# A change to a kernel

A Trainium2 kernel in raw Bass. Each change is traced through the code before it is run; then its result is given, and at the end why.

## The inputs

From the reference program:

~~~python
kernel_name = 'mk_flamingo_gated_d4_seqx_r8_c030b7'
~~~

The reference program's inputs, by name, type and shape:

~~~text
x: float32 [4, 256, 256]
ctx_512: float32 [4, 256, 64]
g_xattn: float32 [4]
g_ffn: float32 [4]
L0_xattn_W_k: float32 [64, 64]
L0_xattn_b_k: float32 [64]
L0_xattn_ln_gamma: float32 [256]
L0_xattn_ln_beta: float32 [256]
L0_ffn_gate_w: float32 [256, 8]
L0_ffn_gate_b: float32 [8]
L0_ffn_expert_w: float32 [8, 256, 256]
L0_ffn_expert_b: float32 [8, 256]
L1_xattn_Wq: float32 [256, 256]
L1_xattn_Wkv_expand: float32 [512, 64]
L1_xattn_Wout: float32 [256, 256]
L1_ffn_w_gate: float32 [1024, 256]
L1_ffn_w_up: float32 [1024, 256]
L1_ffn_w_down: float32 [256, 1024]
L2_xattn_Wq: float32 [64, 64]
L2_xattn_Wk: float32 [64, 64]
L2_xattn_gamma_raw: float32 []
L2_ffn_w12: float32 [8, 256, 256]
L2_ffn_w3: float32 [8, 256, 128]
L2_ffn_router_w: float32 [8, 256]
L2_ffn_expert_bias: float32 [8]
L2_ffn_sw1: float32 [1024, 256]
L2_ffn_sw2: float32 [1024, 256]
L2_ffn_sw3: float32 [256, 1024]
L3_ffn_W_router: float32 [8, 256]
L3_ffn_W_sgate: float32 [1, 256]
L3_ffn_Ws_gate_up: float32 [256, 1408]
L3_ffn_Ws_down: float32 [704, 256]
L3_ffn_We_gate_up: float32 [8, 256, 352]
L3_ffn_We_down: float32 [8, 176, 256]
~~~

## The kernel

This version passes the check below. Parts that the changes do not touch are left out, as marked.

~~~python
from contextlib import ExitStack
import concourse.bass as bass
from concourse import mybir
F32 = mybir.dt.float32
BF16 = mybir.dt.bfloat16
U32 = mybir.dt.uint32
ALU = mybir.AluOpType
ACT = mybir.ActivationFunctionType
X = mybir.AxisListType.X
P = 128
B, S, D, C = 4, 256, 256, 64
T = S // P
DC = D // P
W = T * D
E = 8
H_FFN = 1024
HC = H_FFN // P
# ... lines 18 to 28 left out
TURNS = B // 2
assert TURNS == 2
BANK = 512
ROUND = 1.5 * 2.0 ** 23
QB = 128.0
# ... lines 34 to 36 left out
class Signal:
    def __init__(self, sem, per=1, credit=0):
        self.sem, self.per, self.credit = sem, per, credit
    def count(self, n, k=None):
        return n * self.per + (self.per if k is None else k) + self.credit
# ... lines 42 to 70 left out
def flamingo_gated(nc, x, ctx_512, g_xattn, g_ffn, W_k0, b_k0, ln_gamma, ln_beta, gate_w, gate_b, expert_w, expert_b,
                   Wq1, Wkv1, Wout1, w_gate, w_up, w_down, Wq2, Wk2, gamma_raw, w12, w3, router_w, expert_bias,
                   sw1, sw2, sw3, W_router, W_sgate, Ws_gate_up, Ws_down, We_gate_up, We_down, consts, out):
    with ExitStack() as ctx:
# ... lines 75 to 87 left out
        small = Space(sb("small", [P, 1600]))
# ... lines 89 to 105 left out
        wgT, wuT = sp0.take(DC * H_FFN, BF16), sp0.take(DC * H_FFN, BF16)
# ... lines 107 to 122 left out
        sw1T, sw2T, sw3T = sp2.take(DC * H_FFN), sp2.take(DC * H_FFN), sp2.take(HC * D)
# ... lines 124 to 132 left out
        c1, c2, c3, c4 = ([small.take(T) for _ in range(2)] for _ in range(4))
# ... lines 134 to 146 left out
                                                    (T * 2 * NH1, BF16), (S, BF16, 2 * NH1), (T * NH1,))
        sph = Space(shared)
        qs1 = [sph.take(T * NH1 * K1, BF16) for _ in range(2)]
        ks1 = [sph.take(T * NH1 * (K1 + 2), BF16) for _ in range(2)]
        rest1 = [late[:, k * W:(k + 1) * W] for k in range(2)]
        sp1 = Space(late, 2 * W + 4 * C)
        vpad1 = [sp1.take(T * NH1 * M1) for _ in range(2)]
        xoT1 = [sp1.take(W) for _ in range(2)]
        pexp1 = [late[:, 12288 - (k + 1) * 768:12288 - k * 768] for k in range(2)]
        _, qT3, kT3, vpad3, nmax3, sh3, shT3, rec3 = carve(base, (NH3 // 2 * S, BF16), (KV3 * S, BF16),
                                                           (T * KV3 * M3 + M3,), (T * NH3,), (T * 2 * NH3, BF16),
                                                           (S, BF16, 2 * NH3), (T * NH3,))
        sph = Space(shared)
        qs3 = [sph.take(T * NH3 * 64, BF16) for _ in range(2)]
        ks3 = [sph.take(T * KV3 * P, BF16) for _ in range(2)]
        sp3 = Space(late)
        rest3 = [sp3.take(W) for _ in range(2)]
        pexp3 = [sp3.take(2 * BANK) for _ in range(2)]
        oT13 = [arena[s][:, base[0]:base[0] + 2 * BANK] for s in range(2)]
        _, xq, ha, hb, yqT = carve((2 * W,), (W, BF16), (T * H_FFN,), (T * H_FFN,), (T * H_FFN, BF16))
        sph = Space(shared)
        sg1 = [sph.take(BANK) for _ in range(4)]
        bfly, yqb = sph.take(H_FFN), [sph.take(T * H_FFN, BF16) for _ in range(2)]
        xqT = [sph.take(W, BF16) for _ in range(2)]
        _, hsT2, hrT2 = carve(base, (HC * S,), (T * E * P,))
        sph = Space(shared)
        sg2 = [sph.take(S) for _ in range(4)]
        hr2 = [sph.take(E * H_R2) for _ in range(T)]
        _, hsT3, hrT3 = carve(base, (SC3 * S,), (T * RC3 * P,))
        sph = Space(shared)
        sg3 = [sph.take(S) for _ in range(4)]
        hr3 = [sph.take(E * H_R3) for _ in range(T)]
        ld = {n: sem("ld_" + n) for n in ("x", "ctx", "con", "cols", "ex", "bias", "l1a", "l1f", "sw12", "sw3",
                                          "w12", "w3", "l3")}
        stored = sem("stored")
        const_ready, gates_ready, bias_ready = sem("const_ready"), sem("gates_ready"), sem("bias_ready")
        tanh_ready, egam_ready, wsum_ready, tern_ready = (sem("tanh_ready"), sem("egam_ready"), sem("wsum_ready"),
                                                          sem("tern_ready"))
        bank_drained = [sem(f"bank{k}_drained") for k in range(8)]
        filled = {g: sem("filled_" + g) for g in "ABC"}
        def sig(name, per=1, credit=0):
            return Signal(sem(name), per, credit)
        normed = {l: k * B for k, l in enumerate(("l0x", "l0f", "l1x", "l1f", "l2f", "l3x", "l3f"))}
        xn_ready = sig("xn_ready")
        cx_ready = {l: sig(f"{l}_cx_ready") for l in ("l0x", "l0f", "l1x", "l3x")}
        l0_z_ready, l0_e_ready = sig("l0_z_ready"), sig("l0_e_ready")
        l0_pick_ready, rexp_free = sig("l0_pick_ready"), sig("rexp_free", T, 2)
        aa_ready, sim1_ready = sig("aa_ready"), sig("sim1_ready")
        q1_ready, k1_ready = ({l: sig(f"{l}_{n}") for l in ("l1x", "l3x")}
                              for n in ("q1_ready", "k1_ready"))
        qparts_ready, kparts_ready = ({l: sig(f"{l}_{n}") for l in ("l1x", "l3x")}
                                      for n in ("qparts_ready", "kparts_ready"))
        vpad_ready, pads_ready = sem("vpad_ready"), sem("pads_ready")
        shift_ready = {l: sig(f"{l}_shift_ready") for l in ("l1x", "l3x")}
# ... lines 201 to 207 stand in the diff
        with_credit = (rexp_free, pv_done["l1x"], pv_done["l3x"])
        counts, drains, loop_start = {g: 0 for g in "ABCV"}, [1] * 8, {}
        def plan(loop, turns, **groups):
            loop_start[loop] = list(drains)
            made = {}
            for g, (firsts, wide, keys) in groups.items():
                made[g] = Fills(filled.get(g), counts[g], [psum[:, k * BANK:(k + wide) * BANK] for k in firsts],
                                [bank_drained[k] for k in firsts], [drains[k] for k in firsts], keys, turns)
                counts[g] += turns * len(keys)
                for j in range(len(keys)):
                    drains[firsts[j % len(firsts)]] += turns
            return made
        def streams(*stages):
            return [(k[0], s, *k[1:]) for stage in stages for s in range(2) for k in stage]
        pl = {}
        pl["prep0"] = plan("prep0", 1, A=([0, 1, 2], 1, [("w64",), ("xT", 0), ("xT", 1)]))
        pl["l0x"] = plan("l0x", TURNS, A=([0, 1, 2, 3, 4], 1, streams([("cT",)], [("kv",)], [("oT",)], [("sim",)], [("xT",)])))
        pl["l0f"] = plan("l0f", TURNS,
                         A=([6, 7], 1, streams([("gate",)], [("xT",)])),
                         B=([0, 1, 2, 3], 1, streams([("ex", t, k) for t in range(T) for k in range(E // 2)])),
                         C=([4, 5], 1, streams([("cT",)], [("qk",)], [("sim",)]) + [("AT", 0), ("AT", 1)]))
        pl["prep1"] = plan("prep1", 1, A=([0, 1, 2, 3], 1, [("wq",), ("wkv",), ("wout",)]))
        pl["l1x"] = plan("l1x", TURNS,
                         A=([4, 5], 1, streams([("cT",)],
                                               [("qsT", k) for k in range(4)] + [("ksT", k) for k in range(4)]
                                               + [("max", k) for k in range(12)] + [("shT",)])
                            + [("tok", 0, 0), ("tok", 0, 1), ("oT", 0), ("out", 0), ("xT", 0), ("xT", 1),
                               ("tok", 1, 0), ("tok", 1, 1), ("oT", 1), ("out", 1), ("AT", 0), ("AT", 1)]),
                         B=([0, 2], 2, streams([("q",), ("kv",)], [("sc", k) for k in range(NH1 // 2)])),
                         V=([6], 2, streams([("pv",)])))
        pl["prep1b"] = plan("prep1b", 1, A=([0, 1, 2, 3], 1, [("tern", w, k) for w in range(3) for k in range(2)]))
        pl["prep2a"] = plan("prep2a", 1, A=([0, 1, 2, 3], 1, [("sw", w, k) for w in range(3) for k in range(4)]))
        pl["l1f"] = plan("l1f", TURNS,
                         A=([6, 7], 1, streams([("qT",)], [("xT",)], [("yT", 0), ("yT", 1)], [("dn",)])),
                         B=([0, 1, 2, 3], 1, streams([(w, t, h) for t in range(T) for h in range(2) for w in "gu"])),
                         C=([4, 5], 1, streams([("hT", t, h) for t in range(T) for h in range(2)],
                                               [("had", t, h) for t in range(T) for h in range(2)])))
        pl["prep2b"] = plan("prep2b", 1, A=([0, 1, 2, 3], 1, [("w12", k) for k in range(8)] + [("w3", k) for k in range(4)]
                                           + [("r",)]))
        pl["l2f"] = plan("l2f", TURNS,
                         A=([6, 7], 1, streams([("gate",)]) + [("hrT", 0, t, k) for t in range(T) for k in range(2)]
                            + [("dn", 0), ("xT", 0), ("xT", 1)] + [("hrT", 1, t, k) for t in range(T) for k in range(2)]
                            + [("dn", 1)]),
                         B=([0, 1, 2, 3], 1, streams([("sh", j) for j in range(HC)]
                                                     + [("ro", t, k) for t in range(T) for k in range(E // 2)])))
        pl["l3x"] = plan("l3x", TURNS,
                         A=([4, 5], 1, streams([("qsT", k) for k in range(4)] + [("ksT", k) for k in range(2)]
                                               + [("max", k) for k in range(32)] + [("shT",)])),
                         B=([0, 2], 2, [("sc", 0, k) for k in range(NH3 // 2)] + [("tok", 0)] + [("sc", 1, k) for k in range(2)]
                            + [("xT", 0), ("xT", 1)] + [("sc", 1, k) for k in range(2, NH3 // 2)] + [("tok", 1)]),
                         V=([6], 2, streams([("pv",)])))
        pl["l3f"] = plan("l3f", TURNS,
                         A=([6, 7], 1, streams([("gate",)]) + [("hrT", 0, t, k) for t in range(T) for k in range(3)]
# ... lines 261 to 268 left out
        def own_instruction(eng):
            eng.sem_inc(waits_passed, 1)
        block = ctx.enter_context(nc.Block())
        @block.sync
        def _(sp):
            def load(dst, src, name):
                sp.dma_start(dst, src).then_inc(ld[name], 16)
# ... lines 276 to 298 left out
            load(q3d(raw_f1[2], T, H_FFN), w_down.rearrange("(o p) i -> p o i", p=P), "l1f")
# ... lines 300 to 305 left out
            load(q3d(raw_sw[2], T, H_FFN), sw3.rearrange("(o p) i -> p o i", p=P), "sw3")
            f = pl["l1x"]["A"]
            with sp.Fori(0, TURNS) as i:
# ... lines 309 to 324 left out
            load(q3d(ws_dn, SC3, D)[0:H_S3 - (SC3 - 1) * P, SC3 - 1], Ws_down[(SC3 - 1) * P:H_S3, :], "l3")
            for c in range(DC):
                load(q3d(we_gu, DC, E, 2 * H_R3)[:, c], We_gate_up.rearrange("e (c p) h -> c p e h", p=P)[c], "l3")
            load(q3d(we_dn, RC3, D), We_down.rearrange("e i o -> (e i) o").rearrange("(j p) o -> p j o", p=P), "l3")
            f = pl["l3x"]["A"]
            with sp.Fori(0, TURNS) as i:
                for s in range(2):
                    sp.wait_ge(f.drained(("shT", s)), f.read(i, ("shT", s)))
                    for r in range(2):
                        for par in range(2):
                            row, src = 64 * par + K3 + r, (2 * r + par) * (NH3 // 2)
                            sp.dma_start(qT3[s][row:row + 1, :], shT3[s][src:src + NH3 // 2, :])\
                              .then_inc(shift_in["l3x"].sem, 16)
            out_v = out.rearrange("b (t p) d -> b p t d", p=P)
            with sp.Fori(0, TURNS) as i:
                for s in range(2):
                    n = 2 * i + s
                    sp.wait_ge(x_done.sem, x_done.count(n))
                    sp.dma_start(out_v[n], q3d(xs[:, n, :], T, D)).then_inc(stored, 16)
            sp.wait_ge(stored, 16 * B)
        @block.gpsimd
        def _(pool):
            for signal in with_credit:
                pool.sem_inc(signal.sem, signal.credit)
            for k in range(8):
                pool.sem_inc(bank_drained[k], 1)
            pool.memset(onesb, 1.0)
            pool.wait_ge(ld["con"], 16)
            pool.tensor_copy(identb, ident)
            pool.tensor_copy(conb[:, P:3 * P], con[:, 2 * P:4 * P])
            pool.drain().then_inc(const_ready, 1)
            pool.wait_ge(wsum_ready, 1)
            pool.partition_all_reduce(wmean, wsum, P, bass.bass_isa.ReduceOp.add).then_inc(wsum_ready, 1)
            pool.wait_ge(wsum_ready, 3)
            for w in range(3):
                pool.tensor_scalar(raw_f1[w], raw_f1[w], wscale[:, w:w + 1], ROUND, ALU.mult, ALU.add)
            pool.drain()
            for w in range(3):
                pool.tensor_scalar(raw_f1[w], raw_f1[w], -ROUND, 1.0, ALU.add, ALU.mult)
            pool.drain()
            for w in range(3):
                last = pool.tensor_scalar(tern[w], raw_f1[w], 1.0, -1.0, ALU.min, ALU.max)
            last.then_inc(tern_ready, 1)
            pool.drain()
            for s in range(2):
                pool.memset(vpad1[s], 0.0)
            pool.drain()
            for s in range(2):
                v = vpad1[s].rearrange("p (n x) -> p n x", x=G1 * M1)
                for k in range(G1):
                    at = k * (M1 + HD1 + 1) + HD1
                    pool.memset(v[:, :, at:at + 1], 1.0)
            pool.wait_ge(rexp_free.sem, rexp_free.count(B - 1))
# ... lines 378 to 383 stand in the diff
            for s in range(2):
                pool.memset(vpad3[s], 0.0)
                pool.memset(qs3[s].rearrange("p (h k) -> p h k", k=64)[:, :, K3:], 0.0)
                kv = ks3[s].rearrange("p (h k) -> p h k", k=64)
                pool.memset(kv[:, :, K3:K3 + 2], 1.0)
                pool.memset(kv[:, :, K3 + 2:], 0.0)
            pool.drain()
            for s in range(2):
                for t in range(T):
                    pool.memset(diagonal3(s, t)[:, :, HD3:HD3 + 1], 1.0)
            pool.drain().then_inc(pads_ready, 1)
            with pool.Fori(0, TURNS) as i:
                for s in range(2):
                    n = 2 * i + s
                    pool.wait_ge(cx_ready["l3x"].sem, cx_ready["l3x"].count(n))
                    own_instruction(pool)
                    for t in range(T):
                        pool.tensor_copy(diagonal3(s, t)[:, :, 0:HD3],
                                         cx[s][:, t * C:(t + 1) * C].rearrange("p (j k) -> p j k", k=HD3))
                    pool.drain().then_inc(v_ready.sem, 1)
        @block.tensor
        def _(pe):
            def banks_free(loop):
                for k in range(8):
                    pe.wait_ge(bank_drained[k], loop_start[loop][k])
            def turn(f, i, key, blocks, idn, dt=F32):
                pe.wait_ge(f.drained(key), f.empty(i, key))
                v = f.slot(key)
                v = v if dt is F32 else v.bitcast(dt)
                if blocks[0][2].shape[1] < P:
                    own_instruction(pe)
                for parts, at, src in blocks:
                    k = src.shape[0]
                    last = pe.transpose(v[0:parts, at:at + k], src, idn[0:k, 0:k])
                last.then_inc(f.filled, 1)
            def turn_x(f, i, s, key, src, idn=ident, dt=F32):
                turn(f, i, key, [(P, c * S + t * P, src[:, t * D + c * P:t * D + (c + 1) * P])
                                 for c in range(DC) for t in range(T)], idn, dt)
            def turn_next(loop, i, group="A"):
                for s in range(2):
                    pe.wait_ge(xn_ready.sem, xn_ready.count(normed[loop] + 2 * i + 2 + s))
                    turn_x(pl[loop][group], i, s, ("xT", s), xn[s])
            def next_turned(f, i):
                for s in range(2):
                    pe.wait_ge(f.drained(("xT", s)), f.read(i, ("xT", s)))
            def turn_cx(f, i, s):
                turn(f, i, ("cT", s), [(C, t * P, cx[s][:, t * C:(t + 1) * C]) for t in range(T)], ident)
            pe.wait_ge(ld["con"], 16)
            pe.wait_ge(ld["cols"], 16 * 14)
            pe.wait_ge(const_ready, 1)
            turn(pl["prep0"]["A"], 0, ("w64",), [(C, k * C, raw64[:, k * C:(k + 1) * C]) for k in range(3)], ident)
            for s in range(2):
                pe.wait_ge(xn_ready.sem, xn_ready.count(s))
                turn_x(pl["prep0"]["A"], 0, s, ("xT", s), xn[s])
            next_turned(pl["prep0"]["A"], 0)
            def turn_adjacency(f, i, n, a):
                pe.wait_ge(aa_ready.sem, aa_ready.count(n))
# ... lines 441 to 444 left out
            with pe.Fori(0, TURNS) as i:
                for s in range(2):
                    pe.wait_ge(cx_ready["l0x"].sem, cx_ready["l0x"].count(2 * i + s))
# ... lines 448 to 476 left out
            with pe.Fori(0, TURNS) as i:
                for s in range(2):
                    pe.wait_ge(cx_ready["l0f"].sem, cx_ready["l0f"].count(2 * i + s))
# ... lines 480 to 488 left out
                for s in range(2):
# ... lines 490 to 492 left out
                    own_instruction(pe)
# ... lines 494 to 525 left out
            def attention(layer, i, turn_columns, score_max, n_max, nshift, sh, score_exp, values, n_exp, token_blocks,
                          first_results=None):
                fm, fe = pl[layer]["A"], pl[layer]["B"]
                def shift(s):
                    pe.wait_ge(shift_ready[layer].sem, shift_ready[layer].count(2 * i + s))
# ... lines 531 to 537 left out
                def exponentials(s, between):
                    pe.wait_ge(shift_in[layer].sem, shift_in[layer].count(2 * i + s))
# ... lines 540 to 570 left out
            def turn_columns1(i, s):
                for name, ready, stack, pitch in (("qsT", qparts_ready, qs1, K1), ("ksT", kparts_ready, ks1, K1 + 2)):
                    pe.wait_ge(ready["l1x"].sem, ready["l1x"].count(2 * i + s))
# ... lines 574 to 628 left out
            with pe.Fori(0, TURNS) as i:
                for s in range(2):
                    pe.wait_ge(cx_ready["l1x"].sem, cx_ready["l1x"].count(2 * i + s))
# ... lines 632 to 659 left out
            for k in range(2):
                turn(f, 0, ("tern", 2, k), [(P, (c % 4) * D + o * P, tern[2][:, o * H_FFN + c * P:o * H_FFN + (c + 1) * P])
# ... lines 662 to 670 left out
            for k in range(4):
                turn(f, 0, ("sw", 2, k), [(P, j * D + o * P, raw_sw[2][:, o * H_FFN + (2 * k + j) * P:o * H_FFN + (2 * k + j + 1) * P])
# ... lines 673 to 675 left out
            with pe.Fori(0, TURNS) as i:
                for s in range(2):
                    pe.wait_ge(xq_ready.sem, xq_ready.count(2 * i + s))
                    turn_x(fa, i, s, ("qT", s), xq[s], identb, BF16)
                for s in range(2):
                    pe.wait_ge(fa.drained(("qT", s)), fa.read(i, ("qT", s)))
                    for t in range(T):
                        for h in range(2):
                            for w, wT in (("g", wgT), ("u", wuT)):
                                pe.wait_ge(fb.drained((w, s, t, h)), fb.empty(i, (w, s, t, h)))
                                v = fb.slot((w, s, t, h))
                                for c in range(DC):
                                    at = c * H_FFN + h * BANK
# ... lines 689 to 691 left out
                for s in range(2):
                    for t in range(T):
                        for h in range(2):
                            pe.wait_ge(fb.drained(("u", s, t, h)), fb.read(i, ("u", s, t, h)))
                            turn(fc, i, ("hT", s, t, h), [(P, j * P, ha[s][:, t * H_FFN + (4 * h + j) * P:t * H_FFN + (4 * h + j + 1) * P])
                                                          for j in range(4)], ident)
                for s in range(2):
                    for t in range(T):
                        for h in range(2):
# ... lines 701 to 703 left out
                            for j in range(4):
                                at = t * H_FFN + (4 * h + j) * P
# ... lines 706 to 708 left out
                for s in range(2):
                    for t in range(T):
                        pe.wait_ge(yq_ready.sem, yq_ready.count(2 * i + s, t + 1))
                        turn(fa, i, ("yT", s, t), [(P, c * P, yqb[s][:, t * H_FFN + c * P:t * H_FFN + (c + 1) * P])
                                                   for c in range(HC)], identb, BF16)
                for s in range(2):
                    pe.wait_ge(fa.drained(("dn", s)), fa.empty(i, ("dn", s)))
                    v = fa.slot(("dn", s))
                    for t in range(T):
                        pe.wait_ge(fa.drained(("yT", s, t)), fa.read(i, ("yT", s, t)))
                        for c in range(HC):
                            at = t * H_FFN + c * P
# ... lines 721 to 744 left out
            def shared_up(f, i, s, j, rows, gate_at, up_at, w_g, w_u, width):
                pe.wait_ge(f.drained(("sh", s, j)), f.empty(i, ("sh", s, j)))
                v = f.slot(("sh", s, j))
                for half, wT, at in ((0, w_g, gate_at), (1, w_u, up_at)):
                    for c in range(DC):
                        mm = pe.matmul(v[0:rows, half * S:(half + 1) * S], wT[:, c * width + at:c * width + at + rows],
# ... lines 751 to 754 left out
            with pe.Fori(0, TURNS) as i:
# ... lines 756 to 763 left out
                for s in range(2):
                    for j in range(HC):
                        shared_up(fb, i, s, j, P, j * P, j * P, sw1T, sw2T, H_FFN)
# ... lines 767 to 799 left out
            def turn_queries3(i, s, fills):
                pe.wait_ge(qparts_ready["l3x"].sem, qparts_ready["l3x"].count(2 * i + s))
# ... lines 802 to 804 left out
            def turn_keys3(i, s):
                pe.wait_ge(kparts_ready["l3x"].sem, kparts_ready["l3x"].count(2 * i + s))
# ... lines 807 to 812 left out
            def shift3(i, s):
                pe.wait_ge(shift_ready["l3x"].sem, shift_ready["l3x"].count(2 * i + s))
# ... lines 815 to 845 left out
            def exponentials3(i, s, between):
                fv, n_exp = pl["l3x"]["V"], NH3 // 2
                pe.wait_ge(shift_in["l3x"].sem, shift_in["l3x"].count(2 * i + s))
                for m in range(n_exp + 1):
# ... lines 850 to 852 left out
                    if m == 0:
                        pe.wait_ge(fv.drained(("pv", s)), fv.empty(i, ("pv", s)))
                        pe.wait_ge(v_ready.sem, v_ready.count(2 * i + s))
# ... lines 856 to 894 left out
            with pe.Fori(0, TURNS - 1) as i:
# ... lines 896 to 900 left out
            with pe.Fori(0, TURNS) as i:
# ... lines 902 to 948 left out
        def _(act):
            def move(f, i, key, dst, view, scale=1.0):
                act.wait_ge(f.filled, f.full(i, key))
                v = f.slot(key)
                act.activation(dst, view(v), ACT.Copy, scale=scale).then_inc(f.drained(key), 1)
# ... lines 954 to 965 left out
            with act.Fori(0, TURNS) as i:
# ... lines 967 to 971 left out
                for s in range(2):
                    act.wait_ge(l0_z_ready.sem, l0_z_ready.count(2 * i + s))
                    for t in range(T):
                        last = act.activation(e0[s][:, t * S:(t + 1) * S], z0[s][:, t * S:(t + 1) * S], ACT.Exp,
                                              bias=c1[s][:, t:t + 1], accum_out=c2[s][:, t:t + 1])
# ... lines 977 to 982 left out
            with act.Fori(0, TURNS) as i:
# ... lines 984 to 995 left out
                for s in range(2):
                    n = 2 * i + s
                    act.wait_ge(l0_pick_ready.sem, l0_pick_ready.count(n))
# ... lines 999 to 1013 left out
            def first_parts(places, src, hd, at, n):
                step = 1 if n < 3 else 2
                heads = src.rearrange("p (h k) -> p h k", k=hd)
                dst = places[:, :, at * hd:(at + n * step) * hd].rearrange("p h (a k) -> p h a k", a=n)[:, :, :, 0:hd]
                return act.activation(dst, heads.unsqueeze(2).broadcast_to([P, heads.shape[1], n, hd]), ACT.Copy)
            def turned_queries(layer, i, s, rows, qT, fills=range(4)):
                f = pl[layer]["A"]
                for k in fills:
                    move(f, i, ("qsT", s, k), qT[s][0:rows, k * 1024:(k + 1) * 1024], lambda v: v[0:rows, :].bitcast(BF16))
            fa, fb = pl["l1x"]["A"], pl["l1x"]["B"]
            act.drain()
            with act.Fori(0, TURNS) as i:
# ... lines 1026 to 1041 left out
                act.wait_ge(aa_ready.sem, aa_ready.count(TURNS - 1 + i))
# ... lines 1043 to 1056 left out
            for w, dst in ((0, wgT), (1, wuT), (2, wdT)):
                for k in range(2):
                    move(f, 0, ("tern", w, k), dst[:, k * H_FFN:(k + 1) * H_FFN], lambda v: v.bitcast(BF16))
            f = pl["prep2a"]["A"]
            for w, dst in ((0, sw1T), (1, sw2T), (2, sw3T)):
                for k in range(0, 4, 2):
                    move(f, 0, ("sw", w, k), dst[:, k * BANK:(k + 1) * BANK], whole)
            fa, fb, fc = (pl["l1f"][g] for g in "ABC")
            with act.Fori(0, TURNS) as i:
# ... lines 1066 to 1074 left out
                for s in range(2):
                    for t in range(T):
                        for h in range(2):
                            at = t * H_FFN + h * BANK
                            move(fc, i, ("hT", s, t, h), hb[s][:, at:at + BANK], whole)
                for s in range(2):
                    for t in range(T):
                        move(fc, i, ("had", s, t, 0), ha[s][:, t * H_FFN:t * H_FFN + BANK], whole)
                move_next(fa, i)
                for s in range(2):
                    for t in range(T):
                        move(fa, i, ("yT", s, t), yqT[s][:, t * H_FFN:(t + 1) * H_FFN], lambda v: v.bitcast(BF16))
# ... lines 1087 to 1093 left out
            with act.Fori(0, TURNS) as i:
# ... lines 1095 to 1119 left out
            def first_parts3(i, s):
                qv = qs3[s].rearrange("p (h k) -> p h k", k=64)
                kv = ks3[s].rearrange("p (h u k) -> p h u k", u=2, k=64)
                act.wait_ge(xn_ready.sem, xn_ready.count(normed["l3x"] + 2 * i + s))
                first_parts(qv, xn[s], HD3, 0, 2)
                first_parts(qv, xn[s], HD3, 5, 1).then_inc(q1_ready["l3x"].sem, 1)
                act.wait_ge(cx_ready["l3x"].sem, cx_ready["l3x"].count(2 * i + s))
# ... lines 1127 to 1145 left out
            with act.Fori(0, TURNS - 1) as i:
# ... lines 1147 to 1149 left out
            with act.Fori(0, TURNS) as i:
                for s in range(2):
                    act.wait_ge(lg3_ready.sem, lg3_ready.count(2 * i + s))
                    for t in range(T):
                        act.activation(cw[s][:, t, :], lg[s][:, t, :], ACT.Exp, bias=c1[s][:, t:t + 1],
                                       accum_out=c2[s][:, t:t + 1])
# ... lines 1156 to 1178 left out
        def _(dve):
            def statistics(rows):
                for k, v in enumerate(rows):
                    dve.bn_stats(st[:, k, :], v)
                dve.drain()
                for k in range(len(rows)):
                    dve.bn_aggr(mv[:, k, :], st[:, k, :])
                dve.drain()
            def one_over_root(eps, var_scale=1.0, times=1.0):
                dve.tensor_scalar(var, mv[:, :, 1], var_scale, eps, ALU.mult, ALU.add)
# ... lines 1189 to 1193 left out
                dve.tensor_scalar(rstd.bitcast(U32), newton, -1.0, RSQRT_BITS, ALU.mult, ALU.add)
                dve.drain()
                for step in range(3):
# ... lines 1197 to 1201 left out
                    dve.tensor_scalar(newton, newton, -0.5 * last, 1.5 * last, ALU.mult, ALU.add)
# ... lines 1203 to 1205 left out
            def normalised(k, dst, src):
                return dve.tensor_scalar(dst, src, mv[:, k, 0:1], rstd[:, k:k + 1], ALU.subtract, ALU.mult)
            def x_rows(batches):
                return [xs[:, n, t * D:(t + 1) * D] for n in batches for t in range(T)]
            def norm_x(batches):
                rows = x_rows(batches)
                statistics(rows)
                one_over_root(EPS)
                for s in range(2):
                    for t in range(T):
                        last = normalised(s * T + t, xn[s][:, t * D:(t + 1) * D], rows[s * T + t])
# ... lines 1217 to 1221 left out
            def two_largest(s, scores):
# ... lines 1223 to 1233 left out
                for t in range(T):
                    last = dve.scalar_tensor_tensor(pick[s][:, t, :], iota8, idf[s][:, t, 1:2], oh[s][:, t, :],
                                                    ALU.is_equal, ALU.add)
# ... lines 1237 to 1244 left out
            dve.tensor_tensor(bias_r, bias_f, bias_p[0], ALU.subtract)
# ... lines 1246 to 1248 left out
            dve.tensor_tensor(bias_r, bias_r, bias_p[1], ALU.subtract)
# ... lines 1250 to 1254 left out
            dve.tensor_scalar(gam_s, gam_s, 0.5, 0.5, ALU.mult, ALU.add)
            dve.drain()
            dve.tensor_scalar(keep_a, gam_s, gt[:, 2:3], 0.25, ALU.mult, ALU.mult)
            dve.tensor_scalar(keep_x, gam_s, -1.0, 1.0, ALU.mult, ALU.add)
# ... lines 1259 to 1261 left out
            with dve.Fori(0, TURNS) as i:
                for s in range(2):
                    take_context("l0x", 2 * i + s, s)
                for s in range(2):
                    dve.wait_ge(f.filled, f.full(i, ("kv", s)))
                    v = f.slot(("kv", s))
                    dve.tensor_tensor(q3d(kv0[s], T, C), q3d(v[:, 0:T * C], T, C),
                                      bk_row.unsqueeze(1).broadcast_to([P, T, C]), ALU.add)
                    dve.tensor_scalar(kvT0[s], v[0:C, S:2 * S], bk_col, None, ALU.add).then_inc(f.drained(("kv", s)), 1)
# ... lines 1271 to 1276 left out
                for s in range(2):
# ... lines 1278 to 1284 left out
                    dve.tensor_tensor(z, z, lnb.unsqueeze(1).broadcast_to([P, T, S]), ALU.add)
                    dve.drain()
                    dve.tensor_reduce(c1[s], z, X, ALU.max, negate=True).then_inc(l0_z_ready.sem, 1)
                for s in range(2):
                    n = 2 * i + s
                    dve.wait_ge(l0_e_ready.sem, l0_e_ready.count(n))
                    dve.reciprocal(c3[s], c2[s])
# ... lines 1292 to 1294 left out
                    for t in range(T):
                        xt = xs[:, n, t * D:(t + 1) * D]
                        dve.scalar_tensor_tensor(xt, e0[s][:, t * S:(t + 1) * S], c3[s][:, t:t + 1], xt, ALU.mult, ALU.add)
                dve.drain()
            dve.wait_ge(wsum_ready, 2)
            dve.tensor_scalar(wmean, wmean, 1.0 / (H_FFN * D), EPS, ALU.mult, ALU.max)
# ... lines 1301 to 1312 left out
            def choose(sim, th, aa):
                dve.tensor_scalar(th, th, 1.0, None, ALU.add)
                dve.drain()
                k = (TOPK_ROW - 1) % 8
                for t in range(T):
                    o = slice(t * S, (t + 1) * S)
                    last = dve.scalar_tensor_tensor(aa[:, o], sim[:, o], m8[0][:, t, k:k + 1], th[:, o], ALU.is_ge, ALU.mult)
                last.then_inc(aa_ready.sem, 1)
            def symmetric(f, i, n, aa):
                for t in range(T):
                    dve.wait_ge(f.filled, f.full(i, ("AT", t)))
                    o = slice(t * S, (t + 1) * S)
                    dve.tensor_tensor(adj[:, n, o], f.slot(("AT", t))[:, 0:S], aa[:, o], ALU.add)\
                       .then_inc(f.drained(("AT", t)), 1)
            fa, fb, fc = (pl["l0f"][g] for g in "ABC")
            with dve.Fori(0, TURNS) as i:
                for s in range(2):
                    take_context("l0f", 2 * i + s, s)
                for s in range(2):
                    dve.wait_ge(fa.filled, fa.full(i, ("gate", s)))
                    v = fa.slot(("gate", s))
                    dve.tensor_tensor(lg[s], q3d(v[:, 0:T * E], T, E), gate0_b.unsqueeze(1).broadcast_to([P, T, E]),
                                      ALU.add).then_inc(fa.drained(("gate", s)), 1)
                    dve.drain()
                    two_largest(s, lg[s]).then_inc(l0_pick_ready.sem, 1)
                for s in range(2):
                    n = 2 * i + s
                    if s == 0:
                        dve.wait_ge(fc.drained(("sim", s)), fc.read(i, ("sim", s)))
                        own_instruction(dve)
                        take_largest(sim[s], work[s], range(ROUNDS))
                        choose(sim[s], th[s], aa[s])
                    for t in range(T):
                        dve.wait_ge(fb.drained(("ex", s, t, E // 2 - 1)), fb.read(i, ("ex", s, t, E // 2 - 1)))
                        dve.tensor_reduce(acc0[s][:, t * D:(t + 1) * D], rexp[t].rearrange("p (e d) -> p d e", e=E), X,
                                          ALU.add).then_inc(rexp_free.sem, 1)
                    dve.drain()
                    dve.scalar_tensor_tensor(xs[:, n, :], acc0[s], gt0_half, xs[:, n, :], ALU.mult, ALU.add)
# ... lines 1351 to 1354 left out
            def rest_of_parts(hd, src, first, second, third, rest, read):
                last = dve.tensor_tensor(rest, src, first, ALU.subtract)
# ... lines 1357 to 1359 left out
                for dst in second:
                    dve.tensor_copy(dst, rest)
                dve.drain()
                return dve.tensor_tensor(third, rest, second[0], ALU.subtract)
            def turned_keys(layer, i, s, n, rows, kT):
                f = pl[layer]["A"]
                for k in range(n):
                    dve.wait_ge(f.filled, f.full(i, ("ksT", s, k)))
                    v = f.slot(("ksT", s, k))
                    dve.tensor_copy(kT[s][0:rows, k * 1024:(k + 1) * 1024], v[0:rows, :].bitcast(BF16))\
                       .then_inc(f.drained(("ksT", s, k)), 1)
            def maxima(layer, i, s, n_max, reduce, nmax, hi, lo, shT):
                f = pl[layer]["A"]
                for k in range(n_max):
                    dst, heads = reduce(k)
                    dve.wait_ge(f.filled, f.full(i, ("max", s, k)))
                    v = f.slot(("max", s, k))
                    dve.tensor_reduce(dst, heads(v), X, ALU.max, negate=True).then_inc(f.drained(("max", s, k)), 1)
                dve.drain()
                for t in range(T):
                    dve.tensor_copy(hi(t), nmax(t))
                dve.drain()
                for t in range(T):
                    last = dve.tensor_tensor(lo(t), nmax(t), hi(t), ALU.subtract)
# ... lines 1384 to 1387 left out
            def sums_of_values(layer, i, s, rows):
                f = pl[layer]["V"]
                dve.wait_ge(pv_done[layer].sem, pv_done[layer].count(2 * i + s))
                dve.tensor_copy(oT13[s][0:rows, :], f.slot(("pv", s))[0:rows, :]).then_inc(f.drained(("pv", s)), 1)
            def weighted(f, i, s, kv, hd, rec, dst, one_slot):
                g = D // kv // hd
                for t in range(T):
# ... lines 1395 to 1401 left out
                    last = dve.tensor_tensor(dst[s][:, t * D:(t + 1) * D].rearrange("p (j g k) -> p g j k", j=kv, g=g),
# ... lines 1403 to 1408 left out
            with dve.Fori(0, TURNS) as i:
                for s in range(2):
                    take_context("l1x", 2 * i + s, s)
                for s in range(2):
# ... lines 1413 to 1416 left out
                    dve.wait_ge(q1_ready["l1x"].sem, q1_ready["l1x"].count(n))
# ... lines 1418 to 1420 left out
                    dve.wait_ge(k1_ready["l1x"].sem, k1_ready["l1x"].count(n))
                    own_instruction(dve)
# ... lines 1423 to 1443 left out
                def add_projected(s):
                    dve.wait_ge(fa.filled, fa.full(i, ("out", s)))
                    n, v = 2 * i + s, fa.slot(("out", s))
                    dve.scalar_tensor_tensor(xs[:, n, :], v, gt[:, 1:2], xs[:, n, :], ALU.mult, ALU.add)\
                       .then_inc(fa.drained(("out", s)), 1)
                sums_of_values("l1x", i, 0, M1)
                norm_next(i)
                weighted(fa, i, 0, NH1, HD1, rec1, rest1, False)
                dve.wait_ge(sim1_ready.sem, sim1_ready.count(i))
                own_instruction(dve)
                take_largest(sim1, work1, range(0, 5))
                add_projected(0)
                take_largest(sim1, work1, range(5, 8))
                sums_of_values("l1x", i, 1, M1)
                take_largest(sim1, work1, range(8, 9))
                weighted(fa, i, 1, NH1, HD1, rec1, rest1, False)
                take_largest(sim1, work1, range(9, ROUNDS))
                choose(sim1, th1, aa1)
                add_projected(1)
                symmetric(fa, i, 2 * i + 1, aa1)
                dve.drain()
            f = pl["prep2a"]["A"]
            for w, dst in ((0, sw1T), (1, sw2T), (2, sw3T)):
                for k in range(1, 4, 2):
                    dve.wait_ge(f.filled, f.full(0, ("sw", w, k)))
                    v = f.slot(("sw", w, k))
                    dve.tensor_copy(dst[:, k * BANK:(k + 1) * BANK], v).then_inc(f.drained(("sw", w, k)), 1)
            fa, fb, fc = (pl["l1f"][g] for g in "ABC")
            with dve.Fori(0, TURNS) as i:
                for s in range(2):
                    dve.tensor_reduce(c1[s], q3d(xn[s], T, D), X, ALU.max, apply_absolute_value=True)
                    dve.drain()
                    dve.tensor_scalar(c1[s], c1[s], EPS, None, ALU.max)
                    dve.drain()
                    dve.reciprocal(c2[s], c1[s])
                    dve.tensor_scalar(c3[s], c1[s], wmean[:, 0:1], 1.0 / QB, ALU.mult, ALU.mult)
                    dve.tensor_scalar(c4[s], c1[s], wmean[:, 1:2], 1.0 / QB, ALU.mult, ALU.mult)
                    dve.drain()
                    dve.tensor_scalar(c2[s], c2[s], QB, None, ALU.mult)
                    dve.drain()
                    for t in range(T):
                        o = xn[s][:, t * D:(t + 1) * D]
                        dve.tensor_scalar(o, o, c2[s][:, t:t + 1], ROUND, ALU.mult, ALU.add)
                    dve.drain()
                    dve.tensor_scalar(xq[s], xn[s], ROUND, QB - 1, ALU.subtract, ALU.min).then_inc(xq_ready.sem, 1)
                for s in range(2):
                    for t in range(T):
                        for h in range(2):
                            dve.wait_ge(fb.filled, fb.full(i, ("u", s, t, h)))
                            at, v = t * H_FFN + h * BANK, fb.slot(("u", s, t, h))
                            dve.wait_ge(fb.drained(("g", s, t, h)), fb.read(i, ("g", s, t, h)))
                            dve.scalar_tensor_tensor(ha[s][:, at:at + BANK], v, c4[s][:, t:t + 1], sg1[2 * t + h],
                                                     ALU.mult, ALU.mult).then_inc(fb.drained(("u", s, t, h)), 1)
                norm_next(i)
                for s in range(2):
                    for t in range(T):
# ... lines 1500 to 1530 stand in the diff
                    for t in range(T):
                        xt = xs[:, n, t * D:(t + 1) * D]
                        last = dve.scalar_tensor_tensor(xt, v[:, t * D:(t + 1) * D], c3[s][:, t:t + 1], xt, ALU.mult, ALU.add)
                    last.then_inc(fa.drained(("dn", s)), 1)
                dve.drain()
                rows = x_rows([2 * i + s for s in range(2)])
                statistics(rows)
                one_over_root(EPS)
                for k, row in enumerate(rows):
                    normalised(k, bfly[:, k * D:(k + 1) * D], row)
                dve.drain()
                for s in range(2):
                    n = 2 * i + s
                    dve.scalar_tensor_tensor(xs[:, n, :], bfly[:, s * W:(s + 1) * W], keep_x, xs[:, n, :], ALU.mult, ALU.add)
                dve.drain()
                for s in range(2):
                    n = 2 * i + s
                    dve.scalar_tensor_tensor(xs[:, n, :], adj[:, n, :], keep_a, xs[:, n, :], ALU.mult, ALU.add)
                dve.drain()
            f = pl["prep2b"]["A"]
            for name, m, dst in (("w12", 8, w12T), ("w3", 4, w3T)):
                for k in range(1, m, 2):
                    dve.wait_ge(f.filled, f.full(0, (name, k)))
                    v = f.slot((name, k))
                    dve.tensor_copy(dst[:, k * BANK:(k + 1) * BANK], v).then_inc(f.drained((name, k)), 1)
            fa, fb = pl["l2f"]["A"], pl["l2f"]["B"]
            with dve.Fori(0, TURNS) as i:
                for s in range(2):
                    dve.wait_ge(fa.drained(("gate", s)), fa.read(i, ("gate", s)))
                    dve.tensor_scalar(cw[s], lg[s], 1.0, None, ALU.add)
                    dve.drain()
                    dve.reciprocal(cw[s], cw[s])
                    dve.drain()
                    dve.tensor_tensor(lg[s], cw[s], ebias.unsqueeze(1).broadcast_to([P, T, E]), ALU.add)
                    dve.drain()
                    two_largest(s, lg[s])
                    dve.drain()
                    dve.tensor_tensor(cw[s], cw[s], pick[s], ALU.mult)
                    dve.drain()
                    dve.tensor_reduce(c1[s], cw[s], X, ALU.add)
                    dve.drain()
                    dve.tensor_scalar(c1[s], c1[s], 1e-9, None, ALU.add)
                    dve.drain()
                    dve.reciprocal(c2[s], c1[s])
                    dve.drain()
                    for t in range(T):
                        dve.tensor_scalar(cw[s][:, t, :], cw[s][:, t, :], c2[s][:, t:t + 1], None, ALU.mult)
                    dve.drain()
                for s in range(2):
                    n = 2 * i + s
                    for j in range(HC):
                        dve.wait_ge(fb.filled, fb.full(i, ("sh", s, j)))
                        v = fb.slot(("sh", s, j))
                        dve.wait_ge(sg2_ready.sem, sg2_ready.count(n, j + 1))
                        dve.tensor_tensor(hsT2[s][:, j * S:(j + 1) * S], v[:, S:2 * S], sg2[fb.index[("sh", s, j)] % 4],
                                          ALU.mult).then_inc(fb.drained(("sh", s, j)), 1)
                    for t in range(T):
                        if s == 1:
                            dve.wait_ge(fa.filled, fa.full(i, ("hrT", 0, t, 1)))
                        for k in range(E // 2):
                            dve.wait_ge(fb.filled, fb.full(i, ("ro", s, t, k)))
                            v, sg = fb.slot(("ro", s, t, k)), sg2[fb.index[("ro", s, t, k)] % 4]
                            dve.wait_ge(sg2_ready.sem, sg2_ready.count(n, HC + t * E // 2 + k + 1))
# ... lines 1594 to 1600 left out
                for s in range(2):
                    dve.wait_ge(fa.filled, fa.full(i, ("dn", s)))
                    n, v = 2 * i + s, fa.slot(("dn", s))
                    dve.scalar_tensor_tensor(xs[:, n, :], v, gt[:, 6:7], xs[:, n, :], ALU.mult, ALU.add)\
# ... lines 1605 to 1607 left out
            def split3(i, s):
# ... lines 1609 to 1613 left out
                dve.wait_ge(q1_ready["l3x"].sem, q1_ready["l3x"].count(n))
# ... lines 1615 to 1617 left out
                dve.wait_ge(k1_ready["l3x"].sem, k1_ready["l3x"].count(n))
                own_instruction(dve)
# ... lines 1620 to 1623 left out
                dve.tensor_tensor(place(kv[:, :, 1], 5), rest, place(kv[:, :, 0], 1), ALU.subtract)\
# ... lines 1625 to 1634 left out
            def results3(i, s):
# ... lines 1636 to 1638 left out
                dve.scalar_tensor_tensor(xs[:, n, :], rest3[s], gt[:, 3:4], xs[:, n, :], ALU.mult, ALU.add)
# ... lines 1640 to 1659 left out
            with dve.Fori(0, TURNS - 1) as i:
# ... lines 1661 to 1663 left out
            with dve.Fori(0, TURNS) as i:
                for s in range(2):
# ... lines 1666 to 1671 left out
                    dve.tensor_reduce(c1[s], lg[s], X, ALU.max, negate=True).then_inc(lg3_ready.sem, 1)
                for s in range(2):
                    dve.wait_ge(sc3_ready.sem, sc3_ready.count(2 * i + s))
                    dve.reciprocal(c1[s], c2[s])
                    dve.tensor_scalar(c4[s], c4[s], 1.0, None, ALU.add)
                    dve.drain()
                    dve.reciprocal(c3[s], c4[s])
                    for t in range(T):
                        dve.tensor_scalar(lg[s][:, t, :], cw[s][:, t, :], c1[s][:, t:t + 1], None, ALU.mult)
# ... lines 1681 to 1686 left out
                for s in range(2):
                    n = 2 * i + s
                    for j in range(SC3):
                        dve.wait_ge(fb.filled, fb.full(i, ("sh", s, j)))
                        r, v = min(P, H_S3 - j * P), fb.slot(("sh", s, j))
                        dve.wait_ge(sg3_ready.sem, sg3_ready.count(n, j + 1))
                        dve.tensor_tensor(hsT3[s][0:r, j * S:(j + 1) * S], v[0:r, S:2 * S],
                                          sg3[fb.index[("sh", s, j)] % 4][0:r, :], ALU.mult).then_inc(fb.drained(("sh", s, j)), 1)
                    for t in range(T):
                        if s == 1:
                            dve.wait_ge(fa.filled, fa.full(i, ("hrT", 0, t, 2)))
                        for e in range(E):
                            dve.wait_ge(fb.filled, fb.full(i, ("ro", s, t, e)))
                            v, sg = fb.slot(("ro", s, t, e)), sg3[fb.index[("ro", s, t, e)] % 4]
                            dve.wait_ge(sg3_ready.sem, sg3_ready.count(n, SC3 + t * E + e + 1))
# ... lines 1702 to 1705 left out
                for s in range(2):
                    dve.wait_ge(fa.filled, fa.full(i, ("dnS", s)))
                    n, v = 2 * i + s, fa.slot(("dnS", s))
                    for t in range(T):
                        xt = xs[:, n, t * D:(t + 1) * D]
                        last = dve.scalar_tensor_tensor(xt, v[:, t * D:(t + 1) * D], c3[s][:, t:t + 1], xt, ALU.mult, ALU.add)
# ... lines 1712 to 1715 left out
                    dve.scalar_tensor_tensor(xs[:, n, :], v, gt[:, 7:8], xs[:, n, :], ALU.mult, ALU.add)\
# ... lines 1717 to 1748 left out
~~~

## The check

Each version is built for the chip and then run in the instruction-level simulator with its race detector on. The run must end, and the outputs must be finite and agree with the reference within bounds. A version can fail by a data race, a semaphore race, a deadlock, NaN or inf, wrong values, a read of memory that it has not written, or a refusal by the build. The simulator fills memory that was never written with NaN and refuses most reads of bytes that still belong to an earlier tile. The race detector takes semaphore waits and drains, with what follows from them, as order. Queue order serves between TensorE's matmuls and transposes, except in the row-tile case below; on another engine it does not order a compute instruction's write after an earlier compute instruction's read, whatever the distance. It also counts as data races, when nothing orders them, two engines on one PSUM bank and 32-partition quadrant, reads included; two matmuls from different row tiles of one tiling mode into one bank and quadrant; and two Pool instructions in which different Q7 cores both read or both write the same 16 partitions, the cores being counted from each operand's start partition. A wait on an engine's compute instruction covers its earlier compute instructions. Most reads of SBUF or PSUM bytes last written under another tensor's name are refused, padding included.

## Change 1, to the kernel above

~~~diff
--- before.py
+++ after.py
@@ -201,7 +201,8 @@
         shift_in = {"l1x": sig("l1x_shift_in", 32), "l3x": sig("l3x_shift_in", 64)}
         v_ready = sig("l3x_v_ready")
         pv_done = {"l1x": sig("l1x_pv_done", NH1 // 2, 2), "l3x": sig("l3x_pv_done", NH3 // 2, 2)}
-        xq_ready, yq_ready = sig("xq_ready"), sig("yq_ready", T)
+        xq_ready, y_ready = sig("xq_ready"), sig("y_ready", T)
+        yq_ready = sig("yq_ready", T)
         sg2_ready, sg3_ready = sig("sg2_ready", HC + T * E // 2), sig("sg3_ready", SC3 + T * E)
         lg3_ready, sc3_ready = sig("lg3_ready"), sig("sc3_ready")
         x_done = sig("x_done")
@@ -378,6 +379,16 @@
             for s in range(2):
                 pool.memset(ks1[s].rearrange("p (h k) -> p h k", k=K1 + 2)[:, :, K1:], 1.0)
             pool.drain().then_inc(vpad_ready, 1)
+            with pool.Fori(0, TURNS) as i:
+                for s in range(2):
+                    for t in range(T):
+                        rows = slice(t * H_FFN, (t + 1) * H_FFN)
+                        pool.wait_ge(y_ready.sem, y_ready.count(2 * i + s, t + 1))
+                        own_instruction(pool)
+                        pool.tensor_scalar(ha[s][:, rows], ha[s][:, rows], c2[s][:, t:t + 1], ROUND, ALU.mult, ALU.add)
+                        pool.drain()
+                        pool.tensor_scalar(yqb[s][:, rows], ha[s][:, rows], ROUND, QB - 1, ALU.subtract, ALU.min)\
+                            .then_inc(yq_ready.sem, 1)
             def diagonal3(s, t):
                 return vpad3[s][:, t * KV3 * M3:(t + 1) * KV3 * M3 + M3].rearrange("p (j x) -> p j x", x=M3 + HD3 + 1)
             pool.wait_ge(pl["l2f"]["A"].filled, pl["l2f"]["A"].full(TURNS - 1, ("dn", 1)))
@@ -1500,31 +1511,28 @@
                         dve.wait_ge(fc.drained(("had", s, t, 0)), fc.read(i, ("had", s, t, 0)))
                         dve.wait_ge(fc.filled, fc.full(i, ("had", s, t, 1)))
                         y, z, hi = ha[s][:, t * H_FFN:(t + 1) * H_FFN], bfly, fc.slot(("had", s, t, 1))
-                        dve.tensor_tensor(z[:, 0:4 * P], y[:, 0:4 * P], hi, ALU.add)
-                        dve.tensor_tensor(z[:, 4 * P:], y[:, 0:4 * P], hi, ALU.subtract)\
+                        dve.tensor_tensor(y[:, 4 * P:], y[:, 0:4 * P], hi, ALU.subtract)
+                        dve.tensor_tensor(y[:, 0:4 * P], y[:, 0:4 * P], hi, ALU.add)\
                            .then_inc(fc.drained(("had", s, t, 1)), 1)
                         dve.drain()
-                        for src, dst, width in ((z, y, 2 * P), (y, z, P)):
+                        for src, dst, width in ((y, z, 2 * P), (z, y, P)):
                             a = src.rearrange("p (n two w) -> p n two w", two=2, w=width)
                             b = dst.rearrange("p (n two w) -> p n two w", two=2, w=width)
                             dve.tensor_tensor(b[:, :, 0], a[:, :, 0], a[:, :, 1], ALU.add)
                             dve.tensor_tensor(b[:, :, 1], a[:, :, 0], a[:, :, 1], ALU.subtract)
                             dve.drain()
                         k = slice(t, t + 1)
-                        dve.tensor_reduce(c1[s][:, k], z, X, ALU.max, apply_absolute_value=True)
+                        dve.tensor_reduce(c1[s][:, k], y, X, ALU.max, apply_absolute_value=True)
                         dve.drain()
                         dve.tensor_scalar(c1[s][:, k], c1[s][:, k], H_FFN ** -0.5, EPS, ALU.mult, ALU.max)
                         dve.drain()
                         dve.reciprocal(c2[s][:, k], c1[s][:, k])
                         dve.tensor_scalar(c3[s][:, k], c1[s][:, k], wmean[:, 2:3], 1.0 / QB, ALU.mult, ALU.mult)
                         dve.drain()
-                        dve.tensor_scalar(c2[s][:, k], c2[s][:, k], QB * H_FFN ** -0.5, None, ALU.mult)
+                        dve.tensor_scalar(c2[s][:, k], c2[s][:, k], QB * H_FFN ** -0.5, None, ALU.mult)\
+                           .then_inc(y_ready.sem, 1)
                         dve.tensor_scalar(c3[s][:, k], c3[s][:, k], gt[:, 5:6], None, ALU.mult)
-                        dve.drain()
-                        dve.tensor_scalar(y, z, c2[s][:, k], ROUND, ALU.mult, ALU.add)
-                        dve.drain()
-                        dve.tensor_scalar(yqb[s][:, t * H_FFN:(t + 1) * H_FFN], y, ROUND, QB - 1, ALU.subtract, ALU.min)\
-                           .then_inc(yq_ready.sem, 1)
+                dve.drain()
                 for s in range(2):
                     dve.wait_ge(fa.filled, fa.full(i, ("dn", s)))
                     n, v = 2 * i + s, fa.slot(("dn", s))
~~~

### Trace

1. The diff, hunk by hunk.
   - Semaphores: `y_ready = sig("y_ready", T)` is added, with per=2 and credit 0. `yq_ready` keeps `sig("yq_ready", T)`.
   - Pool: a new `Fori(0, TURNS)` stands after `vpad_ready`. For each (s,t) it waits on `y_ready`, scales `ha[s][:, rows]` in place with `c2[s][:, t:t+1]`, drains, writes `yqb[s][:, rows]` and increments `yq_ready`.
   - DVE butterfly, first stage: the outputs move from `z` (`bfly`) to `y` (`ha`). The difference goes to `y[:, 512:1024]`, then the sum goes to `y[:, 0:512]` in place. Stages two and three run y to z and z to y.
   - DVE tail: the reduce reads `y`. The `c2` scaling increments `y_ready`. The two quantising instructions and their drains leave. One drain is added after the s loop.

2. Counts of the new semaphore. `y_ready.count(n, k) = n*2 + k`. The first trip (i=0, s=0, t=0) waits for 1 and the next for 2. Then s=1 waits for 3 and 4. Turn i=1 waits for 5 to 8. DVE increments once per (s,t) in the same order, 4 per turn and 8 in all. Only DVE increments it and nothing clears it, so a wait for value v means the v-th block has completed through its `c2` scaling.

3. Counts of `yq_ready`. Pool increments it once per (s,t). The PE wait is `yq_ready.count(2*i+s, t+1)`, giving 1 to 8 as before. The incrementer moves wholly from DVE to Pool, so no second source can meet the wait.

4. Does Pool reach its loop, and does anything circle? Pool waits on DVE's `c2` step. DVE later waits for `fa.filled` at `("dn", s)`, which needs the PE `yT` transposes, which need `yq_ready` from Pool. DVE issues all four (s,t) blocks before its first `dn` wait, and none of them waits on Pool. Before its loop Pool does the l1x pads and waits on `rexp_free`, which belongs to l0f. The later `l2f` wait comes after the loop. No cycle appears in the printed lines.

5. Does Pool read finished values of `ha` and `c2`? The third stage writes `y` and is followed by `dve.drain()`, with more drains before the `c2` scaling. That scaling carries the increment on completion, and a wait on an engine's compute instruction covers its earlier compute instructions. Pool's second instruction reads `ha` after `pool.drain()`. Both Pool instructions cover the same partitions core by core. The operands are SBUF only, as the Trainium skill's PSUM page demands of GpSimd, and `c2` is a [P,1] scalar.

6. Could DVE or PE overwrite what Pool still uses? Within a turn each (s,t) has its own half of `ha[s]` and its own column of `c2[s]`. In the next turn DVE writes `c2[s]`, then `ha[s]` after its `sg1` work. It got there past the `dn` waits of the previous turn, each of which follows PE reading `yqb` after `yq_ready`. So Pool's last accesses are behind it. For `yqb` in turn 1, Pool waits on `y_ready` from 5 up, which DVE reaches only after the `dn` results of turn 0, hence after the transposes read `yqb`. Closed.

7. The removed drains. After `c3[s][:, k]` is scaled there is no drain before the next (s,t), but that block writes another column or tensor. The first later reader of `c3` is the `dn` loop, and the added `dve.drain()` precedes it. `bfly` is read last in stage three, which ends with a drain before the next block's stage two writes it. Closed.

8. Does the high half of `ha` have an earlier reader when DVE overwrites it? PE's `hT` transposes read `ha` before the `had` matmuls. DVE waits `fc.filled` at `("had", s, t, 1)`, which follows those on PE. The low half is written by ACT's `move` of `("had", s, t, 0)`, and DVE waits on `fc.drained` for that. These accesses from other engines are ordered.

9. Now the pair inside stage one, with numbers s=0, t=0, so y = `ha[0][:, 0:1024]`.
   - First: `dve.tensor_tensor(y[:, 4 * P:], y[:, 0:4 * P], hi, ALU.subtract)` reads columns 0 to 511 and writes 512 to 1023.
   - Second: `dve.tensor_tensor(y[:, 0:4 * P], y[:, 0:4 * P], hi, ALU.add)` reads columns 0 to 511 and writes columns 0 to 511.
   
   Question: what orders the second's write to columns 0 to 511 after the first's read of them? The `then_inc` sits on the second instruction. The `dve.drain()` comes after both. Neither instruction waits on a semaphore, and no other engine stands between them. Both are on the DVE queue, and the check states that on an engine other than TensorE queue order does not order a write after an earlier read, whatever the distance. The pair is therefore an unordered read and write of the same bytes of `ha[0]`.

10. Could the old code have had the same shape, so that the reading of the rule is too strict? There both stage-one instructions read `y[:, 0:4 * P]` and wrote disjoint halves of `z`, so no write met a read. Stages two and three likewise read one tensor and write the other, with a drain between. The l1f opening block writes `c2`, `c3` and `c4` from `c1` and drains before touching `c2` again. An in-place instruction alone is one access to itself, but here the reader is a separate instruction. The pair is new with this change.

11. It occurs on the first (s,t) of turn 0 and recurs for every (s,t) of both turns. It does not depend on timing between engines, because both instructions are adjacent on one queue.

12. Values would be right if the reads complete first: difference in the high half, sum in the low, then the same stages as before. The finding is thus the missing order, not the arithmetic. Space does not grow, as no buffer is added.

13. Weighing. The Pool handover closes through `y_ready`, `yq_ready` and the `dn` waits, and none of these semaphores has mixed sources. The one fault that is certain on every schedule is the write of `y[:, 0:4 * P]` straight after its read by the preceding DVE instruction with no drain. The forecast is a data race on `ha`, reported in the first l1f turn.

Verdict before the run: it fails with a data race (chance of passing: 4 in 100).

### Result

The version passed the check.

## Why change 1 passed

A near version failed with a data race:

~~~text
RaceCondition: Single-core race (core 0)
READ(small) without proper synchronization with prior op WRITE(small) which is DVE instruction #800, but this READ is only synchronized with DVE instructions through #799.
Prior Instruction I-6433 : DVE TensorScalarPtr out=[dt.float32@small_set+1372:[[1600, 128], [1, 1]]] in=[dt.float32@small_set+1372:[[1600, 128], [1, 1]], dt.float32@small_set+13:[[1600, 128], [1, 1]]] op0=AluOpType.mult reverse0=False op1=AluOpType.bypass reverse1=False apply_transpose=False is_tensor_scalar_addr=False is_scalar_tensor_tensor=False is_tensor_tensor_scan=False negate_second_output=False 
[cut]
~~~

From that version to this one:

~~~diff
--- before.py
+++ after.py
@@ -1533,4 +1533,5 @@
                            .then_inc(y_ready.sem, 1)
                         dve.tensor_scalar(c3[s][:, k], c3[s][:, k], gt[:, 5:6], None, ALU.mult)
+                dve.drain()
                 for s in range(2):
                     dve.wait_ge(fa.filled, fa.full(i, ("dn", s)))
~~~

The easiest break was `c3`. Change 1 moves quantising to Pool and deletes the drain after `dve.tensor_scalar(c3[s][:, k], c3[s][:, k], gt[:, 5:6], None, ALU.mult)`. The "dn" loop reads `c3[s][:, t:t + 1]` as a scalar. Earlier columns are covered by the drains of later (s,t) blocks; the last column, s=1, t=1, has no later block. The single `dve.drain()` after the s loop covers it.

The near version lacks only that line. Its message names a TensorScalarPtr multiplying one `small` column in place, DVE #800, and a read synchronised only through #799. The reader is cut off; likely it is the `scalar_tensor_tensor` of the "dn" loop with s=1, t=1. The deciding rule, from the message and the skill's VectorE page, is that queue order does not make a same-engine read after write safe.

The Pool handover holds because `y_ready` is incremented by the `c2` scaling, after drains that cover `y`, and later turns reach `ha`, `c2` and `yqb` only past the "dn" results.

The in-place stage-one pair was accepted in the run that passed, and the near version's message, as printed, does not name it. Likely the detector compares the second write with that instruction's own read of the same columns; neither run shows the mechanism.

The trace in hindsight. Step 9 went wrong. It took `dve.tensor_tensor(y[:, 0:4 * P], y[:, 0:4 * P], hi, ALU.add)` as an unordered write after the previous instruction's read, straight from the check's sentence on queue order. It assumed without testing that the sentence covers a writer that itself reads exactly the columns it overwrites. Step 10 dismissed that self-read as "one access to itself", step 11 then said that the fault recurs for every (s,t) whatever the timing between engines, and step 13 called it certain on every schedule.

The code shows a contrast: the second instruction streams the same 512 columns in the same order, on a queue the skill calls strict FIFO, while the skill's measured stale cases are reads after writes. That lowers the danger on the chip but does not by itself decide the detector's answer, so certainty was unfounded. Step 7 did visit the decisive place and closed it correctly with the added drain, though without singling out the s=1, t=1 column.

To carry over. When quantising work and its drains move to another engine, find the last producer column whose drain went with them and the line that now orders its first reader. Treat an in-place elementwise writer that itself reads exactly the columns it overwrites, following another reader of the same columns on the same engine, as an uncertain race, not a certain one.
